# A change to a kernel

A Trainium2 kernel in Tile. Each change is traced through the code before it is run; then its result is given, and at the end why.

## The inputs

The reference program's inputs, by name, type and shape:

~~~text
x: float32 [16, 256, 28, 28]
L0_conv_centroids1: float32 [256, 16, 9]
L0_conv_wsub1: float32 [256, 9, 256]
L0_conv_bn1_gamma: float32 [256]
L0_conv_bn1_beta: float32 [256]
L0_conv_bn1_mean: float32 [256]
L0_conv_bn1_var: float32 [256]
L0_conv_centroids2: float32 [256, 16, 9]
L0_conv_wsub2: float32 [256, 9, 256]
L0_conv_bn2_gamma: float32 [256]
L0_conv_bn2_beta: float32 [256]
L0_conv_bn2_mean: float32 [256]
L0_conv_bn2_var: float32 [256]
L0_conv_se_w1: float32 [256, 16]
L0_conv_se_b1: float32 [16]
L0_conv_se_w2: float32 [16, 256]
L0_conv_se_b2: float32 [256]
~~~

## The kernel

This version passes the check below. Parts that the changes do not touch are left out, as marked.

~~~python
from contextlib import ExitStack
import concourse.bass as bass
import concourse.tile as tile
from concourse import mybir
from concourse.masks import make_block_diagonal
from concourse._compat import with_exitstack
F32 = mybir.dt.float32
I32 = mybir.dt.int32
U32 = mybir.dt.uint32
AF = mybir.ActivationFunctionType
ALU = mybir.AluOpType
AX = mybir.AxisListType
PSUM = bass.MemoryType.PSUM
DRAM = bass.MemoryType.DRAM
P = 128
H = W = 28
HW = H * W
PW = 30
NPAD = PW * PW
RT = 14
N = RT * W
PTW = RT * PW
K = 16
S = 9
NS = 9
NST = 18
GN_EPS = 1e-5
BN_EPS = 1e-5
SHIFT = 75.0
LIM = 1.0e36
CLIM = 64.0
MAPC = 7
HROW = NPAD - 1
NPT = 2
NQ = {"pair": 14, "one": 4}
KO = (8, 4, 5, 6, 7, 0, 1, 2, 3)
BLOCKS = ((0, 0), (0, 1), (1, 1), (1, 0))
SLOTS = {"A11": (0, 0), "A12": (1, 0), "S3": (0, 1), "A22": (1, 1), "S1": None, "S2": None, "S4": None}
PRODUCTS = {
    5: ("A11", 0, KO), 6: ("S1", 0, KO[:3]), 7: ("S1", 0, KO[3:]), 8: ("S3", 1, KO), 9: ("S2", 0, KO),
    10: ("S4", 2, KO), 11: ("A12", 3, KO), 12: ("A22", 0, KO),
}
LAST = {0: (12, 2.05), 1: (8, 2.05), 2: (10, 2.05), 3: (11, 2.9)}
def digits(h):
    g, j = h & 7, h >> 3
    return g >> 1, g & 1, j >> 2, j & 3
def tap_row(s):
    dy, dx = divmod(s, 3)
    return dy + (0, 8, 3)[dx]
BIAS_ROW = 11
def rows_of(m, c, a):
    r, c4, mm = c >> 1, 2 * (c & 1) + a, m & 3
    return r, c4, mm, 16 * r + 4 * mm + c4, 16 * (1 - r) + 4 * mm + c4
# ... lines 54 to 74 left out
):
    nc = tc.nc
    B, C, _ = x.shape
    NB = C // P
    RED = se_w1.shape[1]
    const = ctx.enter_context(tc.tile_pool(name="const", bufs=1))
    dram = ctx.enter_context(tc.tile_pool(name="dram", bufs=1, space=DRAM))
    small = ctx.enter_context(tc.tile_pool(name="small", bufs=2))
    p_ring = ctx.enter_context(tc.tile_pool(name="p_ring", bufs=4, space=PSUM))
    gmat = const.tile([P, P], F32, name="gmat")
    make_block_diagonal(nc, gmat, 8)
    ctx.enter_context(tc.manual_schedule())
    def banks(name):
        return p_ring.tile([P, 2, 512], F32, tag="ps", name=name)
    def bank(name):
        return banks(name)[:, 0, :]
    def view(t, off, dims):
        return bass.AP(t.tensor, t.offset + off, [list(d) for d in dims])
    home1 = [dram.tile([C, 2, HROW], F32, name=f"home1_{b}") for b in range(B)]
    home2 = [dram.tile([C, 2, HROW], F32, name=f"home2_{b}") for b in range(B)]
    home1.append(dram.tile([C, 2, HROW], F32, name="home1_x"))
    home2.append(dram.tile([C, 2, HROW], F32, name="home2_x"))
    d_wd = [dram.tile([P, 1024], F32, name=f"d_wd{l}") for l in range(2)]
    d_cwa = dram.tile([P, 1024], F32, name="d_cwa")
    d_cwb = dram.tile([P, 1024], F32, name="d_cwb")
    d_sk = dram.tile([C, S * K], F32, name="d_sk")
    d_ks = dram.tile([C, S * K], F32, name="d_ks")
    d_wa = dram.tile([2 * C, 4 * C], F32, name="d_wa")
    d_wb = dram.tile([C, C], F32, name="d_wb")
    d_ws = {n: dram.tile([P, NS, P], F32, name=f"d_w{n}") for n in ("S1", "S2", "S3", "S4")}
    d_sc = dram.tile([1, C], F32, name="d_sc")
    d_h0 = dram.tile([C, NPAD], F32, name="d_h0")
    nc.scalar.preload_act_table_set("natural_log_exp_and_others")
    io = ctx.enter_context(tc.tile_pool(name="io", bufs=1))
    wpool = ctx.enter_context(tc.tile_pool(name="wpool", bufs=1))
    epool = ctx.enter_context(tc.tile_pool(name="epool", bufs=6))
    rpool = ctx.enter_context(tc.tile_pool(name="rpool", bufs=2))
    xs = {}
    def load_x(b, spare=False):
        if spare:
            t = epool.tile([P, 4, N], F32, tag="e", name="e").rearrange("p i n -> p (i n)")
            t = t.rearrange("p (b n) -> p b n", b=NB)
        else:
            t = io.tile([P, NB, HW], F32, tag="xt", name="xt")
        nc.sync.dma_start(t, x[b].rearrange("(b p) n -> p b n", p=P))
        xs[b] = t
    def load_x0(k):
        if k == 0:
            xs[0] = io.tile([P, NB, HW], F32, tag="xt", name="xt")
        nc.sync.dma_start(xs[0][:, k], x[0, k * P : (k + 1) * P])
    load_x0(0)
    def load(ap, name, eng=None):
        t = const.tile(list(ap.shape), ap.dtype, name=name)
        (eng or nc.sync).dma_start(t, ap)
        return t
    wts = {}
    def load_wd(l, hh, eng=None):
        t = wpool.tile([P, 4, 4, 32], F32, tag=f"wd{hh}", name=f"wd{hh}")
        src = wd1 if l is None else d_wd[l]
        (eng or nc.sync).dma_start(t.rearrange("p a b c -> p (a b c)"), src[:, 512 * hh : 512 * hh + 512])
        wts["wd", hh] = t
    def load_cw(l, hh, eng=None):
        for n, src in (("cwa", cwa1 if l == 0 else d_cwa), ("cwb", cwb1 if l == 0 else d_cwb)):
            t = wpool.tile([P, 4, 4, 32], F32, tag=f"{n}{hh}", name=f"{n}{hh}")
            (eng or nc.sync).dma_start(t.rearrange("p a b c -> p (a b c)"), src[:, 512 * hh : 512 * hh + 512])
            wts[n, hh] = t
    wl = {n: wpool.tile([P, NS, P], F32, name=f"w_{n}") for n in SLOTS}
    def load_w(l, n, eng=None):
        hh, o = SLOTS[n]
        t = wl[n]
        eng = eng or nc.sync
        if l == 0:
            eng.dma_start(t, ws1[:, NS * hh : NS * hh + NS, o * P : (o + 1) * P])
        else:
            eng.dma_start(t[:, 0:8, :], view(d_wa, hh * 8 * P * C + o * P, [[C, P], [P * C, 8], [1, P]]))
            eng.dma_start(t[:, 8, :], d_wb[hh * P : hh * P + P, o * P : (o + 1) * P])
    def load_s(n):
        nc.sync.dma_start(wl[n], d_ws[n])
    def combine(n):
        a, b, op = {
            "S1": ("S3", "A22", ALU.add), "S2": ("S1", "A11", ALU.subtract),
            "S4": ("A12", "S2", ALU.subtract), "S3": ("A11", "S3", ALU.subtract),
        }[n]
        (nc.gpsimd if n in ("S2", "S4") else nc.vector).tensor_tensor(wl[n], wl[a], wl[b], op)
# ... lines 159 to 163 left out
    load_wd(None, 1)
    load_w(0, "A11")
    vecs = load(vec, "vecs", nc.gpsimd)
    w1_sb = const.tile([P, NB, 2 * RED], F32, name="w1_sb")
    w2_sb = const.tile([2 * RED, P], F32, name="w2_sb")
    b1_sb = const.tile([2 * RED, 1], F32, name="b1_sb")
    halves = const.tile([2 * RED, NB], F32, name="halves")
    nc.gpsimd.memset(halves, 0.0)
    nc.gpsimd.memset(halves[:RED, 0:1], 1.0)
    nc.gpsimd.tensor_scalar(halves[:, 1:2], halves[:, 0:1], -1.0, 1.0, op0=ALU.mult, op1=ALU.add)
    def load_se():
        for k in range(NB):
            nc.sync.dma_start(w1_sb[:, :, k * RED : (k + 1) * RED], se_w1.rearrange("(b p) r -> p b r", p=P))
            nc.sync.dma_start(w2_sb[k * RED : (k + 1) * RED], se_w2[:, k * P : (k + 1) * P])
            nc.sync.dma_start(b1_sb[k * RED : (k + 1) * RED], se_b1.rearrange("(p o) -> p o", o=1))
# ... lines 179 to 184 left out
    pts = [const.tile([P, 8, PTW], F32, name=f"pt{i}") for i in range(NPT)]
    hpads = [io.tile([P, NPAD], F32, tag="pc", name="hpad", bufs=4) for _ in range(NB)]
    xpads = [io.tile([P, NPAD], F32, tag="pc", name="xpad", bufs=4) for _ in range(NB)]
    qs = {
        "pair": [const.tile([P, 2, N], F32, name=f"qp{i}") for i in range(NQ["pair"])],
        "one": [const.tile([P, N], F32, name=f"qo{i}") for i in range(NQ["one"])],
    }
    nc.gpsimd.tensor_scalar(gmat, gmat, 1.0 / 8.0, None, op0=ALU.mult)
    mhalf = const.tile([P, NB], F32, name="mhalf")
    nc.gpsimd.memset(mhalf, -0.5)
    nc.vector.memset(xpads[0], 0.0)
    nc.gpsimd.memset(xpads[1], 0.0)
    def rsqrt(dst, src, eps, n):
        t = small.tile([P, n], F32, name="rs_t")
        nc.gpsimd.tensor_scalar(t, src, eps, None, op0=ALU.add)
        nc.gpsimd.tensor_tensor(dst, t, mhalf[:, :n], ALU.pow)
    nb2_sb = const.tile([P, NB], F32, name="nb2_sb")
    half_sum = const.tile([P, N], F32, name="half_sum")
    wsum = const.tile([P, 8 * B], F32, name="wsum")
    bn = []
    def setup_bn():
        nc.vector.tensor_scalar_mul(nb2_sb, vecs[:, :, 8], -1.0)
        for l in range(2):
            ga, be, mu, va = (vecs[:, :, 4 * l + i] for i in range(4))
            sc = const.tile([P, NB], F32, name=f"bnsc{l}")
            sh = const.tile([P, NB], F32, name=f"bnsh{l}")
            rsqrt(sc, va, BN_EPS, NB)
            nc.vector.tensor_mul(sc, sc, ga)
            nc.vector.tensor_mul(sh, mu, sc)
            nc.vector.tensor_sub(sh, be, sh)
            bn.append((sc, sh))
    cst = const.tile([P, 64], F32, name="cst")
    def center_sq(wf, c0, w, eng=None):
        sq = rpool.tile([P, N], F32, tag="r", name="sq")
        (eng or nc.vector).tensor_mul(sq[:, :w], wf[:, c0 : c0 + w], wf[:, c0 : c0 + w])
        return sq
    def center_add(wf, c0, w, sq):
        ps = bank("sqp")
        nc.tensor.matmul(ps[:, :w], lhsT=nhalf_sb, rhs=sq[:, :w], start=True, stop=True)
        nc.vector.tensor_add(wf[:, c0 : c0 + w], wf[:, c0 : c0 + w], ps[:, :w])
    def center_mean(wf, n, eng=None):
        g = wf.rearrange("p (g k) -> p g k", k=K)
        nc.vector.tensor_reduce(cst[:, : n // K], g, axis=AX.X, op=ALU.add)
        nc.vector.tensor_scalar_mul(cst[:, : n // K], cst[:, : n // K], 1.0 / K)
        (eng or nc.vector).tensor_sub(g, g, cst[:, : n // K].unsqueeze(2).to_broadcast([P, n // K, K]))
    def center(wf, n):
        for c0 in range(0, n, 256):
            center_add(wf, c0, 256, center_sq(wf, c0, 256))
        center_mean(wf, n)
    def keep_wd(hh):
        nc.gpsimd.dma_start(d_wd[0][:, 512 * hh : 512 * hh + 512], wts["wd", hh].rearrange("p a b c -> p (a b c)"))
    nrm = const.tile([P, B + 1, 3, NB], F32, name="nrm")
    gst = {}
    def gn_stats(b, k):
        if k == 0:
            gst[b] = (
                small.tile([P, NB, 2, 6], F32, name="gn_st"),
                small.tile([P, NB, 2], F32, name="gn_mv"),
            )
        st, mv = gst[b]
        for i in range(2):
            nc.vector.bn_stats(st[:, k, i, :], xs[b][:, k, i * (HW // 2) : (i + 1) * (HW // 2)])
        nc.vector.bn_aggr(mv[:, k, :], st[:, k])
    def gn_mean(b, k0=0, n=NB):
        st, mv = gst[b]
        ps = bank("gnp")[:, : 2 * n]
        nc.tensor.matmul(
            ps, lhsT=gmat, rhs=mv[:, k0 : k0 + n].rearrange("p b t -> p (b t)"), start=True, stop=True
        )
        gm = small.tile([P, NB, 2], F32, name="gn_gm")
        nc.vector.tensor_copy(gm[:, :n].rearrange("p b t -> p (b t)"), ps)
        dv = small.tile([P, NB], F32, name="gn_dv")
        nc.vector.tensor_sub(dv[:, :n], mv[:, k0 : k0 + n, 0], ps.rearrange("p (b t) -> p b t", t=2)[:, :, 0])
        nc.vector.tensor_mul(dv[:, :n], dv[:, :n], dv[:, :n])
        gst[b, "m"] = gm, dv
    def gn_var(b, k0=0, n=NB):
        gm, dv = gst.pop((b, "m"))
        ps = bank("gnp")[:, :n]
        nc.tensor.matmul(ps, lhsT=gmat, rhs=dv[:, :n], start=True, stop=True)
        var = small.tile([P, NB], F32, name="gn_var")
        nc.vector.tensor_add(var[:, :n], gm[:, :n, 1], ps)
        mean, rstd, shift = (nrm[:, b, i, k0 : k0 + n] for i in range(3))
        nc.vector.tensor_copy(mean, gm[:, :n, 0])
        rsqrt(rstd, var[:, :n], GN_EPS, n)
        nc.gpsimd.tensor_tensor(shift, mean, rstd, ALU.mult)
        nc.gpsimd.tensor_scalar(shift, shift, -1.0, None, op0=ALU.mult)
    def grid(t):
        return t.rearrange("p (r w) -> p r w", w=PW)
    def gn_apply(b, k):
        nc.scalar.activation(
            grid(xpads[k])[:, 1 : H + 1, 1 : W + 1], xs[b][:, k].rearrange("p (r w) -> p r w", w=W), AF.Identity,
            bias=nrm[:, b, 2, k : k + 1], scale=nrm[:, b, 1, k : k + 1],
        )
    def twice(t):
        return view(t, 0, [t.ap[0], [1, 2], [1, HROW]])
    def to_home1(b, k, half=None):
        if k == NB - 1:
            xs.pop(b)
        p0, p1 = (0, P) if half is None else (64 * half, 64 * half + 64)
        nc.sync.dma_start(home1[b][k * P + p0 : k * P + p1], twice(xpads[k][p0:p1]))
    def patches(u, p, single=None):
        hm = (home1 if u["l"] == 0 else home2)[u["b"]]
        at0 = ((u["hh"] * P + 8 * 8 * p) * 2) * HROW + RT * u["t"] * PW
        pt = u["pt", p]
        for dy in range(3):
            nc.sync.dma_start(
                pt[dy::8, :, : PTW - 2],
                view(hm, at0 + dy * PW, [[HROW, 16], [16 * HROW, 8], [1, PTW - 2]]),
            )
            (single or nc.sync).dma_start(
                pt[3 + dy :: 16, :, : PTW - 2],
                view(hm, at0 + dy * PW + 2, [[2 * HROW, 8], [16 * HROW, 8], [1, PTW - 2]]),
            )
    def logits(u, mm):
# ... lines 299 to 311 left out
    def exps(u, mm):
        eg = epool.tile([P, 4, N], F32, tag="e", name="e")
        for i, bk in enumerate(u.pop(("lg", mm))):
            nc.scalar.activation(eg[:, 2 * i : 2 * i + 2, :], bk[:, :, :N], AF.Exp, scale=2.0)
        u["e", mm] = eg
    def wide_copy(u, mm):
        eg = epool.tile([P, 4, N], F32, tag="e", name="e")
        for i, bk in enumerate(u.pop(("lg", mm))):
            nc.scalar.copy(eg[:, 2 * i : 2 * i + 2, :], bk[:, :, :N])
        u["e", mm] = eg
    def wide_turn(u, mm):
        z = io.tile([P, 4 * N], F32, tag="pb", name="z")
        nc.vector.transpose(z, u["e", mm].rearrange("p i n -> p (i n)"))
        mx = small.tile([P, N // 4], F32, name="mx", bufs=1)
        zk = z.rearrange("p (g k) -> p g k", k=K)
        nc.vector.tensor_reduce(mx, zk, axis=AX.X, op=ALU.max)
        u["z", mm] = z, mx
    def wide_sub(u, mm):
        z, mx = u["z", mm]
        zk = z.rearrange("p (g k) -> p g k", k=K)
        nc.gpsimd.tensor_tensor(zk, zk, mx.unsqueeze(2).to_broadcast([P, N // 4, K]), ALU.subtract)
    def wide_back(u, mm):
        z, _ = u.pop(("z", mm))
        nc.vector.transpose(u["e", mm].rearrange("p i n -> p (i n)"), z)
    def wide_exp(u, mm):
        eg = u["e", mm].rearrange("p i n -> p (i n)")
        nc.scalar.activation(eg, eg, AF.Exp, scale=2.0)
    def num_a(u, mm):
        bs = banks("na")
        es = u["e", mm]
        for i in range(4):
            for r in range(2):
                nc.tensor.matmul(
                    bs[32 * i : 32 * i + 32, r, :N],
                    lhsT=wts["cwa", u["hh"]][64 * r : 64 * r + 64, mm, i, :],
                    rhs=es[64 * r : 64 * r + 64, i, :],
                    start=True, stop=True,
                )
        u["na", mm] = bs
    def num_b(u):
        bs = banks("nb")
        for mm in range(4):
# ... lines 354 to 363 left out
    def split_b(u):
        b0 = u["nb"][:, 0]
        r = rpool.tile([P, N], F32, tag="r", name="r")
        nc.scalar.activation(r, b0[:, :N], AF.Identity, bias=zero, scale=m_hi)
        q = qs["one"][u["qi", 4]]
        nc.scalar.activation(q, b0[:, :N], AF.Identity, bias=zero, scale=m_lo)
        u["r"] = r
        u["q", 8] = q
    def join_b(u):
        b1 = u.pop("nb")[:, 1]
        r, q, w = u["r"], u["q", 8], u["w"]
        nc.vector.scalar_tensor_tensor(
            r, b1[:, :N], m_lo, r, op0=ALU.mult, op1=ALU.add, accum_out=wsum[:, w : w + 1]
        )
        nc.vector.scalar_tensor_tensor(q, b1[:, :N], m_hi, q, op0=ALU.mult, op1=ALU.add)
    def recip_dve(u):
        nc.vector.reciprocal(u["r"], u["r"])
    def mask_of(k):
        if k == 8:
            return [(xx + 16) % 32 for xx in range(32)]
        mm, r = divmod(k, 2)
        return [16 * (1 - r) + 4 * mm + (xx >> 3) for xx in range(32)]
    def spread(u, mm):
        if mm == 4:
            rb = rpool.tile([P, N], F32, tag="rb1", name="rb1", bufs=1)
            nc.vector.stream_shuffle(rb, u["r"], mask_of(8))
        else:
            rb = rpool.tile([P, 2, N], F32, tag="rb", name="rb", bufs=4)
            for r in range(2):
                nc.vector.stream_shuffle(rb[:, r, :], u["r"], mask_of(2 * mm + r))
        u["rb", mm] = rb
    def pair(u, mm):
        return qs["pair"][u["qi", mm]]
    def scale_q(u, mm):
        q = u["q", 8] if mm == 4 else pair(u, mm)
        nc.gpsimd.tensor_tensor(q, q, u.pop(("rb", mm)), ALU.mult)
    def copy_a(u, mm):
        for r in range(2):
            u["q", 2 * mm + r] = pair(u, mm)[:, r, :]
        nc.scalar.copy(pair(u, mm), u.pop(("na", mm))[:, :, :N])
    def scale_a(u, mm):
        rb = u.pop(("rb", mm))
        for r in range(2):
            u["q", 2 * mm + r] = pair(u, mm)[:, r, :]
        nc.vector.tensor_mul(pair(u, mm), u.pop(("na", mm))[:, :, :N], rb)
    accs = {}
    def product(key, us, w, ks, first=True, last=True):
        if first:
            accs[key] = bank("acc")
        for n, k in enumerate(ks):
            nc.tensor.matmul(
                accs[key][:, :N], lhsT=wl[w][:, k, :], rhs=us["q", k],
                start=first and n == 0, stop=last and n == len(ks) - 1,
            )
    def mix(out_u, mm, in0, in1):
        if mm == 4:
            nc.gpsimd.tensor_tensor(out_u["q", 8], in0["q", 8], in1["q", 8], ALU.subtract)
        else:
            nc.gpsimd.tensor_tensor(pair(out_u, mm), pair(in0, mm), pair(in1, mm), ALU.subtract)
    ys = {}
    def region(l, b, o, t):
        if l == 0:
            return grid(hpads[o])[:, 1 + RT * t : 1 + RT * t + RT, 1 : W + 1]
        if (b, o) not in ys:
            ys[b, o] = io.tile([P, HW], F32, tag="pc", name="y", bufs=4)
        return ys[b, o][:, N * t : N * t + N]
    def acc_of(l, key):
        a = accs[key][:, :N]
        return a.rearrange("p (r w) -> p r w", w=W) if l == 0 else a
    def half(l):
        return half_sum.rearrange("p (r w) -> p r w", w=W) if l == 0 else half_sum
    def place(l, b, o):
        return half(l) if o is None else region(l, b, *o)
    def acc_copy(l, b, dst, key):
        nc.scalar.copy(place(l, b, dst), acc_of(l, key))
        accs.pop(key)
    def acc_add(l, b, dst, key, other=(), op=ALU.add, pop=True):
        other = place(l, b, dst if other == () else other)
        if op == ALU.add:
            nc.vector.tensor_tensor(place(l, b, dst), acc_of(l, key), other, op)
        else:
            nc.vector.tensor_tensor(place(l, b, dst), other, acc_of(l, key), op)
        if pop:
            accs.pop(key)
    def reg_add(l, b, dst, a0, a1):
        nc.gpsimd.tensor_tensor(place(l, b, dst), place(l, b, a0), place(l, b, a1), ALU.add)
    def norm_out(l, b, o, t, src=None):
        sc, sh = bn[l]
# ... lines 452 to 455 left out
        else:
            if (b, "sum") not in ys:
                ys[b, "sum"] = small.tile([P, NB, 2], F32, name="ysum")
# ... lines 459 to 462 left out
    def norm_both(b, o):
        sc, sh = bn[1]
        if o == 0:
            ys[b, "sum"] = small.tile([P, NB, 2], F32, name="ysum")
        nc.scalar.activation(
            ys[b, o], ys[b, o], AF.Identity, bias=sh[:, o : o + 1], scale=sc[:, o : o + 1],
            accum_out=ys[b, "sum"][:, o, 0:1],
        )
    idx = {}
    def to_home2(b, o, r, src=None):
        nc.gpsimd.indirect_dma_start(
            out=home2[b].rearrange("c u n -> (c u) n"),
            out_offset=bass.IndirectOffsetOnAxis(ap=idx["col", o, 5 + r][:, 0:1], axis=0),
            in_=(hpads[o] if src is None else src)[:, r : r + HROW], in_offset=None,
        )
    score = const.tile([P, NB], F32, name="score")
    posn = const.tile([P, NB], F32, name="posn")
    csum = const.tile([P, NB], F32, name="csum")
    def code_load(o):
        c2 = io.tile([P, 1568], F32, tag="pb", name="c2")
        nc.sync.dma_start(c2[:, : S * K], sk2[o * P : (o + 1) * P, :])
        idx["c2"] = c2
    def code_spread(o):
        c2 = idx.pop("c2")
        mean = small.tile([P, S], F32, name="cmean")
        g = c2[:, : S * K].rearrange("p (s k) -> p s k", k=K)
        d = c2[:, 256 : 256 + S * K].rearrange("p (s k) -> p s k", k=K)
        nc.vector.tensor_reduce(csum[:, o : o + 1], c2[:, : S * K], axis=AX.X, op=ALU.max)
        nc.vector.tensor_scalar_mul(c2[:, 512 : 512 + S * K], c2[:, : S * K], -1.0)
        m2 = small.tile([P, 1], F32, name="cm2")
        nc.vector.tensor_reduce(m2, c2[:, 512 : 512 + S * K], axis=AX.X, op=ALU.max)
        nc.vector.tensor_max(csum[:, o : o + 1], csum[:, o : o + 1], m2)
        nc.vector.tensor_reduce(mean, g, axis=AX.X, op=ALU.add)
        nc.vector.tensor_scalar_mul(mean, mean, 1.0 / K)
        nc.vector.tensor_sub(d, g, mean.unsqueeze(2).to_broadcast([P, S, K]))
        nc.vector.tensor_scalar_max(c2[:, 256 : 256 + S * K], c2[:, 256 : 256 + S * K], 0.0)
        pk = small.tile([P, K], F32, name="pk")
        nc.vector.tensor_reduce(
            pk, c2[:, 256 : 256 + S * K].rearrange("p (s k) -> p k s", k=K), axis=AX.X, op=ALU.add
        )
        nc.vector.tensor_reduce(posn[:, o : o + 1], pk, axis=AX.X, op=ALU.max)
    def rank_score(o):
        nc.vector.tensor_reduce(score[:, o : o + 1], hpads[o], axis=AX.X, op=ALU.max)
        nc.vector.tensor_mul(score[:, o : o + 1], score[:, o : o + 1], posn[:, o : o + 1])
    def rank_keep(o):
        nc.sync.dma_start(view(d_sc, o * P, [[1, P], [1, 1]]), score[:, o : o + 1])
    def h0_keep(o):
        nc.sync.dma_start(d_h0[o * P : (o + 1) * P, :], hpads[o])
    def rank_row():
        row = io.tile([P, 1568], F32, tag="pb", name="row")
        nc.sync.dma_start(row[:, :C], view(d_sc, 0, [[0, P], [1, C]]))
        nc.sync.dma_start(row[:, C : 3 * C], before)
        idx["row"] = row
    def rank_make(o):
        row = idx["row"]
        eq, gt = row[:, 768:1024], row[:, 1024:1280]
        s = score[:, o : o + 1]
        nc.vector.scalar_tensor_tensor(
            eq, row[:, :C], s, row[:, C * (1 + o) : C * (2 + o)], op0=ALU.is_equal, op1=ALU.mult
        )
        nc.vector.scalar_tensor_tensor(gt, row[:, :C], s, eq, op0=ALU.is_gt, op1=ALU.add)
        rf = small.tile([P, 1], F32, name="rf")
        nc.vector.tensor_reduce(rf, gt, axis=AX.X, op=ALU.add)
        ri = small.tile([P, 1], U32, name="ri", bufs=2)
        nc.vector.tensor_copy(ri, rf)
        idx["rank", o] = ri
    def rank_look(o):
        t = const.tile([P, MAPC], U32, name=f"idx{o}")
        nc.gpsimd.indirect_dma_start(
            out=t, out_offset=None, in_=ids,
            in_offset=bass.IndirectOffsetOnAxis(ap=idx["rank", o][:, 0:1], axis=0),
        )
        idx[o] = t
    def rank_cols(o):
        for col in range(MAPC):
            c = const.tile([P, 1], U32, name=f"col{o}{col}")
            nc.gpsimd.tensor_copy(c, idx[o][:, col : col + 1])
            idx["col", o, col] = c
    def scatter(dst, col, o, src):
        nc.gpsimd.indirect_dma_start(
            out=dst, out_offset=bass.IndirectOffsetOnAxis(ap=idx["col", o, col][:, 0:1], axis=0),
            in_=src, in_offset=None,
        )
    pw = {}
    def stage():
        pw["st"] = io.tile([P, 1568], F32, tag="pb", name="st")
        return pw["st"]
    def h0_load(o):
        nc.sync.dma_start(stage()[:, :NPAD], d_h0[o * P : (o + 1) * P, :])
    def h0_put(o, r):
        to_home2(0, o, r, pw["st"])
    def codes_load(o):
        st = stage()
        nc.sync.dma_start(st[:, : S * K], sk2[o * P : (o + 1) * P, :])
        nc.sync.dma_start(st[:, 256 : 256 + S * K], ks2[o * P : (o + 1) * P, :])
    def codes_put(o, i):
        scatter((d_sk, d_ks)[i], i, o, pw["st"][:, 256 * i : 256 * i + S * K])
    def sub_load(o, part):
        n = 4 * C if part < 2 else C
        nc.sync.dma_start(stage()[:, :n], wsub2[o * P : (o + 1) * P, part * 4 * C : part * 4 * C + n])
    def sub_put(o, part):
        n = 4 * C if part < 2 else C
        scatter(d_wa if part < 2 else d_wb, 2 + part, o, pw["st"][:, :n])
    def prep_wd0():
        st = stage()
        nc.gpsimd.memset(st[:, :512], 0.0)
        for s in range(S):
            nc.sync.dma_start(
                st[tap_row(s) :: 16, :512].rearrange("p (a k) -> p a k", k=K),
                view(d_sk, s * K, [[S * K, 8], [8 * S * K, 32], [1, K]]),
            )
    def prep_wd1():
        st = pw["st"]
        f = st[:, 512:1536].rearrange("p (g a k) -> p g a k", a=2, k=K)
        for a in range(2):
            nc.vector.tensor_scalar(
                f[:, :, a, :], st[:, :512].rearrange("p (g k) -> p g k", k=K),
                m_wd[:, a : a + 1], None, op0=ALU.mult,
            )
    def prep_wd2(part):
        pw["sq"] = center_sq(pw["st"][:, 512:1536], 384 * part, min(384, 1024 - 384 * part), nc.gpsimd)
    def prep_wd3(part):
        center_add(pw["st"][:, 512:1536], 384 * part, min(384, 1024 - 384 * part), pw["sq"])
    def prep_wd4():
        st = pw.pop("st")
        center_mean(st[:, 512:1536], 1024, nc.gpsimd)
        f = st[:, 512:1536].rearrange("p (g n) -> p g n", n=32)
        nc.gpsimd.tensor_sub(f, f, kbias.unsqueeze(1).to_broadcast([P, 32, 32]))
        nc.sync.dma_start(d_wd[1], st[:, 512:1536])
    def prep_cw0():
        st = stage()
        for g in range(8):
            nc.sync.dma_start(
                st[16 * g : 16 * g + 16, : 32 * S].rearrange("p (g s) -> p g s", s=S),
                view(d_ks, g * 32 * S * K, [[S, K], [S * K, 32], [1, S]]),
            )
    def prep_cwa():
        st = pw["st"]
        src = st[:, : 32 * S].rearrange("p (g s) -> p g s", s=S)
        f = st[:, 512:1536].rearrange("p (g n) -> p g n", n=32)
        for c in range(4):
            nc.vector.tensor_scalar(f[:, :, 8 * c : 8 * c + 8], src[:, :, 0:8], m_cw[:, c : c + 1], None, op0=ALU.mult)
        nc.sync.dma_start(d_cwa, st[:, 512:1536])
    def prep_cwb(part):
        st = pw["st"]
        src = st[:, : 32 * S].rearrange("p (m i s) -> p m i s", i=4, s=S)
        f = st[:, 512:1536].rearrange("p (m i n) -> p m i n", i=4, n=32)
        for m in range(2 * part, 2 * part + 2):
            nc.gpsimd.tensor_copy(f[:, m], m_b[:, m % 4, :].unsqueeze(1).to_broadcast([P, 4, 32]))
            nc.gpsimd.tensor_mul(f[:, m], f[:, m], src[:, m, :, 8:9].to_broadcast([P, 4, 32]))
            nc.gpsimd.tensor_add(f[:, m], f[:, m], ones_b[:, m % 4, :].unsqueeze(1).to_broadcast([P, 4, 32]))
        if part == 3:
            pw.pop("st")
            nc.sync.dma_start(d_cwb, st[:, 512:1536])
    def sums_load(k0):
        st = stage()
        n = min(2, NS - k0)
        for hh in range(2):
            for o in range(2):
                at0 = 256 * (2 * hh + o)
                if n == 2:
                    nc.sync.dma_start(
                        st[:, at0 : at0 + 256].rearrange("p (s n) -> p s n", n=P),
                        view(d_wa, (hh * 8 + k0) * P * C + o * P, [[C, P], [P * C, 2], [1, P]]),
                    )
                else:
                    nc.sync.dma_start(st[:, at0 : at0 + P], d_wb[hh * P : hh * P + P, o * P : (o + 1) * P])
    def sums_put(k0):
        st = pw.pop("st")
        n = min(2, NS - k0)
        f = {w: st[:, 256 * i : 256 * i + P * n] for i, w in enumerate(("A11", "A21", "A12", "A22", "S1"))}
        for dst, a, b, op in (
            ("S1", "A21", "A22", ALU.add), ("A21", "A11", "A21", ALU.subtract),
            ("A22", "S1", "A11", ALU.subtract), ("A12", "A12", "A22", ALU.subtract),
        ):
            nc.gpsimd.tensor_tensor(f[dst], f[a], f[b], op)
        for n0, w in (("S1", "S1"), ("S3", "A21"), ("S2", "A22"), ("S4", "A12")):
            nc.sync.dma_start(d_ws[n0][:, k0 : k0 + n, :], f[w].rearrange("p (s n) -> p s n", n=P))
    se = {}
    def se_hidden(b):
        ysum = ys[b, "sum"]
        ps = bank("sep")[: 2 * RED, :1]
# ... lines 645 to 650 left out
        hid = small.tile([2 * RED, 1], F32, name="se_hid")
        nc.scalar.activation(hid, ps, AF.Relu, bias=b1_sb, scale=1.0 / HW)
        se[b] = small.tile([2 * RED, NB], F32, name="se_hh")
        nc.scalar.activation(se[b], halves, AF.Copy, scale=hid)
    def se_gate(b):
        ps = bank("sep")[:, :NB]
        nc.tensor.matmul(ps, lhsT=w2_sb, rhs=se[b], start=True, stop=True)
        gt = small.tile([P, NB], F32, name="se_gt")
        for k in range(NB):
            nc.scalar.activation(
                gt[:, k : k + 1], ps[:, k : k + 1], AF.Exp, bias=nb2_sb[:, k : k + 1], scale=-1.0
            )
        nc.vector.tensor_scalar_add(gt, gt, 1.0)
        nc.vector.reciprocal(gt, gt)
        se[b] = gt
    def finish_gate(b, k):
        y = ys[b, k]
        nc.scalar.activation(y, y, AF.Copy, scale=se[b][:, k : k + 1])
    def finish_norm(b, k):
        if k == 0:
            if b == B - 1:
                ys[b, "t"] = epool.tile([P, 4, N], F32, tag="e", name="xn").rearrange("p i n -> p (i n)")
            else:
                ys[b, "t"] = io.tile([P, 1568], F32, tag="pb", name="xn")
        nc.scalar.activation(
            ys[b, "t"][:, HW * k : HW * k + HW], xs[b][:, k], AF.Identity,
            bias=nrm[:, b, 2, k : k + 1], scale=nrm[:, b, 1, k : k + 1],
        )
    def finish_sum(b, k):
        nc.gpsimd.tensor_tensor(ys[b, k], ys[b, k], ys[b, "t"][:, HW * k : HW * k + HW], ALU.add)
        if k == NB - 1:
            ys.pop((b, "t"))
    def finish_relu(b, k):
        nc.scalar.activation(ys[b, k], ys[b, k], AF.Relu)
    def finish_add(b, k):
        nc.gpsimd.tensor_tensor(ys[b, k], ys[b, k], xs[b][:, k], ALU.add)
    def finish_fast(b, k):
        y = ys[b, k]
        t = ys[b, "t"][:, HW * k : HW * k + HW]
        nc.vector.scalar_tensor_tensor(y, y, se[b][:, k : k + 1], t, op0=ALU.mult, op1=ALU.add)
        if k == NB - 1:
            ys.pop((b, "t"))
        nc.vector.scalar_tensor_tensor(y, y, 0.0, xs[b][:, k], op0=ALU.max, op1=ALU.add)
    def store(b, k, dst=None, eng=None):
        (eng or nc.sync).dma_start(out[b, k * P : (k + 1) * P, :] if dst is None else dst, ys.pop((b, k)))
        if k == NB - 1:
            se.pop(b)
            xs.pop(b)
            ys.pop((b, "sum"))
    fl = const.tile([P, 4], F32, name="fl")
    fi = const.tile([1, 1], I32, name="fi")
    def flags():
        ok = epool.tile([P, 4, N], F32, tag="e", name="ok").rearrange("p i n -> p (i n)")
        ok = ok[:, : 16 * B].rearrange("p (a n) -> p a n", a=2)
        nc.vector.tensor_scalar(ok[:, 0], wsum, LIM, None, op0=ALU.is_le)
        nc.vector.tensor_scalar(ok[:, 1], wsum, 0.0, None, op0=ALU.is_ge)
        nc.vector.tensor_reduce(fl[:, 0:1], ok.rearrange("p a n -> p (a n)"), axis=AX.X, op=ALU.min)
        nc.vector.tensor_scalar(fl[:, 0:1], fl[:, 0:1], -1.0, 1.0, op0=ALU.mult, op1=ALU.add)
        nc.vector.tensor_reduce(fl[:, 2:3], csum, axis=AX.X, op=ALU.max)
        nc.vector.tensor_scalar(fl[:, 2:3], fl[:, 2:3], CLIM, None, op0=ALU.is_gt)
        nc.vector.tensor_add(fl[:, 0:1], fl[:, 0:1], fl[:, 2:3])
        nc.vector.memset(fl[:, 3:4], 1.0)
    def flag_sum():
        ps = bank("flp")[:, :1]
        nc.tensor.matmul(ps[0:1], lhsT=fl[:, 3:4], rhs=fl[:, 0:1], start=True, stop=True)
        nc.vector.tensor_copy(fi, ps[0:1])
    jobs = {}
    def at(cl, sub, f, *a, **kw):
        jobs.setdefault((cl, sub), []).append((f, a, kw))
    blocks = []
    for l in range(2):
        for b in range(B):
            for r, (hh, t) in enumerate(BLOCKS):
                blocks.append({"l": l, "b": b, "t": t, "hh": hh, "r": r})
    homes = []
    for j, u in enumerate(blocks):
        gi, g = 8 * (j // 4), 2 * j
        for mm in range(5):
            kind = "one" if mm == 4 else "pair"
            homes.append(((g + 3, 1.1) if 2 <= mm < 4 else (g + 2, 1.4), 1, j, mm, kind))
            homes.append(((gi + LAST[u["r"]][0], LAST[u["r"]][1]), 0, j, mm, kind))
    free = {kind: list(range(n)) for kind, n in NQ.items()}
    for _, alloc, j, mm, kind in sorted(homes):
        if alloc:
            blocks[j]["qi", mm] = free[kind].pop(0)
        else:
            free[kind].append(blocks[j]["qi", mm])
    for j, u in enumerate(blocks):
        g = 2 * j
        u["w"] = j
        wide = u["l"] == 1 and u["hh"] == 0
        for p in range(2):
            u["pt", p] = pts[p]
            at(g + p - NPT, 0.5, patches, u, p, nc.gpsimd if 0 < g + p < 5 else None)
            for q in range(2):
                mm = 2 * p + q
                at(g + p, 0.1 + 0.1 * q, logits, u, mm)
                if wide and mm == 0:
                    at(g, 0.12, wide_copy, u, mm)
                    at(g, 0.9, wide_turn, u, mm)
                    at(g, 0.95, wide_sub, u, mm)
                    at(g + 1, 0.3, wide_back, u, mm)
                    at(g + 1, 0.9, wide_exp, u, mm)
                else:
                    at(g + p, 0.12 + 0.1 * q, exps, u, mm)
        h = g + 2 if j else 1
        at(h, 1.3, num_b, u)
        at(h, 1.4, split_b, u)
        at(h, 1.5, join_b, u)
        at(h, 1.6, recip_dve, u)
        at(h, 1.7, spread, u, 4)
        at(h, 1.71, scale_q, u, 4)
        for mm in range(2):
            at(h, 1.35, num_a, u, mm)
            at(h, 1.45, copy_a, u, mm)
            at(h + 1, 1.8 + 0.01 * mm, spread, u, mm)
            at(h + 1, 1.8 + 0.01 * mm, scale_q, u, mm)
        for mm in range(2, 4):
            at(*((h, 1.8) if mm == 2 else (h + 1, 0.05)), spread, u, mm)
            at(h + 1, 1.0, num_a, u, mm)
            at(h + 1, 1.1, scale_a, u, mm)
    for l in range(2):
        for b in range(B):
            n = l * B + b
            g = 8 * n
            us = blocks[4 * n : 4 * n + 4]
            for c, (w, r, ks) in PRODUCTS.items():
                at(g + c - (c == 5 and n == 0), 2.0, product, (n, c), us[r], w, ks)
            for mm in (4, 2, 3, 0, 1):
                at(g + 5, 2.5, mix, us[0], mm, us[1], us[0])
                at(g + 7, 2.5 if mm < 2 else 1.75, mix, us[1], mm, us[2], us[1])
                at(*((g + 7, 2.6) if n < B - 1 else (g + 8, 1.0)), mix, us[0], mm, us[2], us[0])
                at(g + 10, 1.0, mix, us[0], mm, us[0], us[3])
            c11, c12, c21, c22 = (0, 0), (0, 1), (1, 0), (1, 1)
            at(g + (6 if n else 5), 0.0, acc_copy, l, b, c11, (n, 5))
            at(g + 7, 0.0, acc_copy, l, b, None, (n, 6))
            at(g + 8, 0.0, acc_add, l, b, None, (n, 7))
            at(g + 9, 0.0, acc_add, l, b, c21, (n, 8), c11)
            at(g + 10, 0.0, acc_add, l, b, c22, (n, 9), c11, pop=False)
            at(g + 10, 0.01, acc_add, l, b, c21, (n, 9))
            at(g + 10, 0.05, reg_add, l, b, c12, c22, None)
            at(g + 10, 0.06, reg_add, l, b, c22, c21, None)
            at(g + 11, 0.0, acc_add, l, b, c12, (n, 10))
            at(g + 12, 0.0, acc_add, l, b, c11, (n, 11))
            at(g + 13, 0.0, acc_add, l, b, c21, (n, 12), op=ALU.subtract)
            if l == 0 or b == B - 1:
                at(g + 11, 1.9, norm_out, l, b, *c12)
                at(g + 11, 1.91, norm_out, l, b, *c22)
                at(g + 12, 0.3, norm_out, l, b, *c11)
                at(g + 13, 0.3, norm_out, l, b, *c21)
            else:
                for o in range(NB):
                    at(g + 12 + o, 0.3, norm_both, b, o)
            if l == 0:
                for o in range(2):
                    if b == 0:
                        at(g + 12 + o, 0.35, rank_score, o)
                        at(g + 12 + o, 0.6, rank_keep, o)
                        at(g + 12 + 2 * o, 0.65, h0_keep, o)
                    else:
                        for r in range(2):
                            at(g + 12 + o + (o and r), (1.72, 2.9)[r] if o == 0 else (1.805, 2.9)[r], to_home2, b, o, r)
                if b + 1 < B:
                    at(*((g - 1, 2.6) if b else (3, 1.66)), load_x, b + 1)
                    for q in range(NB):
                        at(g + (1 + q if b else 5), 0.3, gn_stats, b + 1, q)
                    at(g + (3 if b else 5), 2.1, gn_mean, b + 1)
                    at(*((g + 4, 2.1) if b else (6, 0.25)), gn_var, b + 1)
                    for q in range(NB):
                        at(*((g + 5, 0.9) if b else (6, 0.3)), gn_apply, b + 1, q)
                        at(*((g + 5, 1.9) if b else (6, 0.4)), to_home1, b + 1, q)
            else:
                last = b == B - 1
                at(*((g + 11, 0.6) if last else (g + 13, 2.6)), load_x, b, last)
                at(g + 13, 2.1, se_hidden, b)
                at(g + 14, 1.05 if last else 2.1, se_gate, b)
                for q in range(NB):
                    at(*((g + 12, 0.4) if last else (g + 19, 0.9)), finish_norm, b, q)
                    if not last:
                        at(g + 19, 0.91, finish_gate, b, q)
                        at(g + 20, 0.05, finish_sum, b, q)
                        at(g + 20, 0.9, finish_relu, b, q)
                        at(g + 21, 0.05, finish_add, b, q)
                        at(g + 21, 0.06, store, b, q)
                    else:
                        at(g + 14, 1.92, finish_fast, b, q)
                        at(g + 14, 1.92, store, b, q)
                if b == B - 1:
                    at(g + 11, 0.65, flags)
                    at(g + 12, 2.9, flag_sum)
    at(4, 0.6, load_cw, 0, 1)
    at(3, 1.65, load_w, 0, "S3")
    at(3, 1.65, load_w, 0, "A22")
    at(6, 0.6, load_w, 0, "A12")
    for c, sub, m in ((5, 1.96, "S1"), (6, 1.96, "S3"), (7, 2.65, "S2"), (8, 1.96, "S4")):
        at(c, sub, combine, m)
    for hh in range(2):
        at(6, 2.7, keep_wd, hh)
    for o in range(2):
        at(8 + 2 * o, 0.6, code_load, o)
        at(9 + 2 * o, 1.9, code_spread, o)
    at(14, 0.7, rank_row)
    for o in range(2):
        at(15 + o, 1.9, rank_make, o)
        at(17, 1.805, rank_look, o)
    for o in range(2):
        at(18 + o, 2.7, rank_cols, o)
        at(20 + 2 * o, 0.6, h0_load, o)
        for r in range(2):
            at(*(((21, 1.77), (21, 1.808)), ((23, 2.7), (25, 1.78)))[o][r], h0_put, o, r)
        at(32 + 2 * o, 0.6, codes_load, o)
        for i in range(2):
            at(33 + 2 * o, 1.78 if o == i == 0 else 1.805, codes_put, o, i)
        for part in range(3):
            c = 36 + 6 * o + 2 * part
            at(c, 0.6, sub_load, o, part)
            at(c + 1, (1.77, 2.7, 1.78, 1.805)[(3 * o + part) % 4 if o == 0 else (3, 0, 1)[part]], sub_put, o, part)
    at(49, 0.6, prep_wd0)
    at(51, 0.3, prep_wd1)
    for part in range(3):
        at(51 + 2 * part, 1.9, prep_wd2, part)
        at(52 + 2 * part, 2.1, prep_wd3, part)
    at(59, 1.9, prep_wd4)
    at(60, 0.6, prep_cw0)
    at(61, 1.9, prep_cwa)
    for part in range(4):
        at((67, 68, 75, 76)[part], 2.3, prep_cwb, part)
    at(92, 2.3, load_se)
    for n in range(5):
        at(82 + 8 * n, 0.6, sums_load, 2 * n)
        at(83 + 8 * n, 2.3, sums_put, 2 * n)
    g = 8 * B
# ... lines 883 to 885 left out
    at(g + 2, 2.2, load_cw, 1, 1)
    at(g - 2, 2.2, load_w, 1, "A11")
    at(g, 0.6, load_s, "S1")
    at(g + 1, 0.6, load_s, "S3")
    at(g + 2, 0.6, load_s, "S2")
    at(g + 3, 0.6, load_s, "S4")
    at(g + 4, 0.6, load_w, 1, "A12")
    at(g + 5, 0.6, load_w, 1, "A22")
    def norm0(k):
        gn_stats(0, k)
        gn_mean(0, k, 1)
        gn_var(0, k, 1)
        gn_apply(0, k)
    def flat_wd(hh):
        return wts["wd", hh].rearrange("p a b c -> p (a b c)")
    squares = []
    def center_wd1(part):
        wf = flat_wd(1)
        if part == 0:
            squares.extend(center_sq(wf, c0, 256) for c0 in (0, 256))
        else:
            for c0 in (0, 256):
                center_add(wf, c0, 256, squares[c0 // 256])
            center_mean(wf, 512)
    nc.vector.memset(pts[0][:, :4], 1.0)
    nc.scalar.activation(
        pts[1], xpads[0][:, :PTW].unsqueeze(1).to_broadcast([P, 8, PTW]), AF.Identity, bias=1.0, scale=1.0
    )
    norm0(0)
    for i in range(2):
        to_home1(0, 0, i)
    nc.vector.memset(pts[0][:, 4:], 1.0)
    center(flat_wd(0), 512)
    norm0(1)
    at(-0.5, 0.7, to_home1, 0, 1)
    at(-0.4, 0.7, center_wd1, 0)
    at(1, 1.25, center_wd1, 1)
    at(1, 1.96, setup_bn)
    for t in hpads:
        at(1, 1.95, nc.gpsimd.memset, t, 0.0)
    for key in sorted(jobs):
        for f, a, kw in jobs[key]:
            f(*a, **kw)
    rv = nc.values_load(fi[0:1, 0:1], min_val=0, max_val=2 * P, skip_runtime_bounds_check_because="a sum of flags")
    with tc.If(rv > 0):
        with tc.For_i(0, B, 1) as it:
            t = io.tile([P, NB, HW], F32, tag="xt", name="xt")
            nc.gpsimd.dma_start(t, x[bass.ds(it, 1)].rearrange("o (b p) n -> p (o b) n", p=P))
            xs[B] = t
            hpads[:] = [io.tile([P, NPAD], F32, tag="pc", name="hpad", bufs=4) for _ in range(NB)]
            xpads[:] = [io.tile([P, NPAD], F32, tag="pc", name="xpad", bufs=4) for _ in range(NB)]
            for hp in hpads + xpads:
                nc.vector.memset(hp, 0.0)
            for k in range(NB):
                gn_stats(B, k)
            gn_mean(B)
            gn_var(B)
            for k in range(NB):
                gn_apply(B, k)
                nc.gpsimd.dma_start(home1[B][k * P : (k + 1) * P], twice(xpads[k]))
            for l in range(2):
                for hh in range(2):
                    load_wd(l, hh)
                    load_cw(l, hh)
                for n, at0 in SLOTS.items():
                    if at0:
                        load_w(l, n)
                for t2 in range(2):
                    us = []
                    for hh in range(2):
# ... lines 956 to 959 left out
                        for mm in range(4):
                            if mm % 2 == 0:
                                u["pt", mm // 2] = pts[mm // 2]
                                patches(u, mm // 2)
                            logits(u, mm)
                            wide_copy(u, mm)
# ... lines 966 to 972 left out
                        recip_dve(u)
                        spread(u, 4)
                        scale_q(u, 4)
                        for mm in range(4):
                            spread(u, mm)
                            num_a(u, mm)
                            scale_a(u, mm)
                    for o in range(2):
                        names = ("A11", "A12") if o == 0 else ("S3", "A22")
                        for hh in range(2):
                            product("g", us[hh], names[hh], range(NS), hh == 0, hh == 1)
                        norm_out(l, B, o, t2, acc_of(l, "g"))
                        accs.pop("g")
                if l == 0:
# ... lines 987 to 996 left out
_NAMES = ("L0_conv_centroids", "L0_conv_wsub")
# ... lines 998 to 1010 left out
    before = np.zeros((P, 2, ch), np.float32)
    for c0 in range(ch):
        i, a, m, c = digits(c0)
        r, c4, mm, rn, rs = rows_of(m, c, a)
# ... lines 1015 to 1056 left out
def kernel(**inputs):
# ... lines 1058 to 1063 left out
    args = [nc.dram_tensor(n, a.shape, _mybir.dt.from_np(a.dtype), kind="ExternalInput").ap() for n, a in arrays.items()]
    flat = arrays["in_x"].shape
    args.append(nc.dram_tensor("out_0_dram", flat, _mybir.dt.float32, kind="ExternalOutput").ap())
# ... lines 1067 to 1071 left out
~~~

## The check

Each version is built for the chip and then run in the instruction-level simulator with its race detector on. The run must end, and the outputs must be finite and agree with the reference within bounds. A version can fail by a data race, a semaphore race, a deadlock, NaN or inf, wrong values, a read of memory that it has not written, or a refusal by the build. The simulator fills memory that was never written with NaN and refuses most reads of bytes that still belong to an earlier tile. Tile gives a tile its slot at its first write; tiles of one tag take their slots in the order in which the code first writes them, while other ready work may be reordered; a deadlock over slots is found when the kernel is built. The race detector takes semaphore waits and drains, with what follows from them, as order. Queue order serves between TensorE's matmuls and transposes, except in the row-tile case below; on another engine it does not order a compute instruction's write after an earlier compute instruction's read, whatever the distance. It also counts as data races, when nothing orders them, two engines on one PSUM bank and 32-partition quadrant, reads included; two matmuls from different row tiles of one tiling mode into one bank and quadrant; and two Pool instructions in which different Q7 cores both read or both write the same 16 partitions, the cores being counted from each operand's start partition. A wait on an engine's compute instruction covers its earlier compute instructions. Most reads of SBUF or PSUM bytes last written under another tensor's name are refused, padding included.

## Change 1, to the kernel above

~~~diff
--- before.py
+++ after.py
@@ -255,7 +255,8 @@
         nc.vector.tensor_copy(gm[:, :n].rearrange("p b t -> p (b t)"), ps)
         dv = small.tile([P, NB], F32, name="gn_dv")
         nc.vector.tensor_sub(dv[:, :n], mv[:, k0 : k0 + n, 0], ps.rearrange("p (b t) -> p b t", t=2)[:, :, 0])
-        nc.vector.tensor_mul(dv[:, :n], dv[:, :n], dv[:, :n])
+        for i in range(n):
+            nc.vector.tensor_scalar_mul(dv[:, i : i + 1], dv[:, i : i + 1], dv[:, i : i + 1])
         gst[b, "m"] = gm, dv
     def gn_var(b, k0=0, n=NB):
         gm, dv = gst.pop((b, "m"))
@@ -491,7 +492,7 @@
         nc.vector.tensor_scalar_mul(c2[:, 512 : 512 + S * K], c2[:, : S * K], -1.0)
         m2 = small.tile([P, 1], F32, name="cm2")
         nc.vector.tensor_reduce(m2, c2[:, 512 : 512 + S * K], axis=AX.X, op=ALU.max)
-        nc.vector.tensor_max(csum[:, o : o + 1], csum[:, o : o + 1], m2)
+        nc.vector.tensor_scalar_max(csum[:, o : o + 1], csum[:, o : o + 1], m2[:, 0:1])
         nc.vector.tensor_reduce(mean, g, axis=AX.X, op=ALU.add)
         nc.vector.tensor_scalar_mul(mean, mean, 1.0 / K)
         nc.vector.tensor_sub(d, g, mean.unsqueeze(2).to_broadcast([P, S, K]))
@@ -503,9 +504,14 @@
         nc.vector.tensor_reduce(posn[:, o : o + 1], pk, axis=AX.X, op=ALU.max)
     def rank_score(o):
         nc.vector.tensor_reduce(score[:, o : o + 1], hpads[o], axis=AX.X, op=ALU.max)
-        nc.vector.tensor_mul(score[:, o : o + 1], score[:, o : o + 1], posn[:, o : o + 1])
+        nc.vector.tensor_scalar_mul(score[:, o : o + 1], score[:, o : o + 1], posn[:, o : o + 1])
+        wide = small.tile([P, 32], F32, name="score_w")
+        nc.vector.tensor_copy(wide, score[:, o : o + 1].to_broadcast([P, 32]))
+        turned = small.tile([P, 32], F32, name="score_t")
+        nc.vector.transpose(turned, wide)
+        idx["turned", o] = turned
     def rank_keep(o):
-        nc.sync.dma_start(view(d_sc, o * P, [[1, P], [1, 1]]), score[:, o : o + 1])
+        nc.sync.dma_start(view(d_sc, o * P, [[32, 4], [1, 32]]), idx["turned", o][::32, :])
     def h0_keep(o):
         nc.sync.dma_start(d_h0[o * P : (o + 1) * P, :], hpads[o])
     def rank_row():
@@ -515,12 +521,14 @@
         idx["row"] = row
     def rank_make(o):
         row = idx["row"]
-        eq, gt = row[:, 768:1024], row[:, 1024:1280]
+        eq, gt = row[:, 768:1024], (row[:, 1024:1280] if o else row[:, 1280:1536])
         s = score[:, o : o + 1]
-        nc.vector.scalar_tensor_tensor(
-            eq, row[:, :C], s, row[:, C * (1 + o) : C * (2 + o)], op0=ALU.is_equal, op1=ALU.mult
-        )
-        nc.vector.scalar_tensor_tensor(gt, row[:, :C], s, eq, op0=ALU.is_gt, op1=ALU.add)
+        nc.vector.tensor_scalar(eq, row[:, :C], s, None, op0=ALU.is_equal)
+        nc.vector.tensor_scalar(gt, row[:, :C], s, None, op0=ALU.is_gt)
+        nc.gpsimd.tensor_tensor(eq, eq, row[:, C * (1 + o) : C * (2 + o)], ALU.mult)
+        nc.gpsimd.tensor_tensor(gt, gt, eq, ALU.add)
+    def rank_sum(o):
+        gt = idx["row"][:, 1024:1280] if o else idx["row"][:, 1280:1536]
         rf = small.tile([P, 1], F32, name="rf")
         nc.vector.tensor_reduce(rf, gt, axis=AX.X, op=ALU.add)
         ri = small.tile([P, 1], U32, name="ri", bufs=2)
@@ -741,7 +749,7 @@
         wide = u["l"] == 1 and u["hh"] == 0
         for p in range(2):
             u["pt", p] = pts[p]
-            at(g + p - NPT, 0.5, patches, u, p, nc.gpsimd if 0 < g + p < 5 else None)
+            at(g + p - NPT, 0.5, patches, u, p, nc.gpsimd if g + p == 1 else None)
             for q in range(2):
                 mm = 2 * p + q
                 at(g + p, 0.1 + 0.1 * q, logits, u, mm)
@@ -761,10 +769,15 @@
         at(h, 1.7, spread, u, 4)
         at(h, 1.71, scale_q, u, 4)
         for mm in range(2):
-            at(h, 1.35, num_a, u, mm)
-            at(h, 1.45, copy_a, u, mm)
-            at(h + 1, 1.8 + 0.01 * mm, spread, u, mm)
-            at(h + 1, 1.8 + 0.01 * mm, scale_q, u, mm)
+            if j < 2:
+                at(h + 1, 0.06, spread, u, mm)
+                at(h + 1, 0.07 if j else 1.01, num_a, u, mm)
+                at(h + 1, 0.08 if j else 1.11, scale_a, u, mm)
+            else:
+                at(h, 1.35, num_a, u, mm)
+                at(h, 1.45, copy_a, u, mm)
+                at(h + 1, 1.8 + 0.01 * mm, spread, u, mm)
+                at(h + 1, 1.8 + 0.01 * mm, scale_q, u, mm)
         for mm in range(2, 4):
             at(*((h, 1.8) if mm == 2 else (h + 1, 0.05)), spread, u, mm)
             at(h + 1, 1.0, num_a, u, mm)
@@ -796,17 +809,17 @@
             if l == 0 or b == B - 1:
                 at(g + 11, 1.9, norm_out, l, b, *c12)
                 at(g + 11, 1.91, norm_out, l, b, *c22)
-                at(g + 12, 0.3, norm_out, l, b, *c11)
+                at(g + 12, 1.46, norm_out, l, b, *c11)
                 at(g + 13, 0.3, norm_out, l, b, *c21)
             else:
                 for o in range(NB):
-                    at(g + 12 + o, 0.3, norm_both, b, o)
+                    at(g + 12 + o, 0.3 if o else 1.46, norm_both, b, o)
             if l == 0:
                 for o in range(2):
                     if b == 0:
-                        at(g + 12 + o, 0.35, rank_score, o)
-                        at(g + 12 + o, 0.6, rank_keep, o)
-                        at(g + 12 + 2 * o, 0.65, h0_keep, o)
+                        at(g + 12 + o, 0.35 if o else 1.91, rank_score, o)
+                        at(g + 12 + o, 0.6 if o else 1.92, rank_keep, o)
+                        at(g + 12 + 2 * o, 0.65 if o else 1.93, h0_keep, o)
                     else:
                         for r in range(2):
                             at(g + 12 + o + (o and r), (1.72, 2.9)[r] if o == 0 else (1.805, 2.9)[r], to_home2, b, o, r)
@@ -829,7 +842,7 @@
                     if not last:
                         at(g + 19, 0.91, finish_gate, b, q)
                         at(g + 20, 0.05, finish_sum, b, q)
-                        at(g + 20, 0.9, finish_relu, b, q)
+                        at(g + 20, 1.46, finish_relu, b, q)
                         at(g + 21, 0.05, finish_add, b, q)
                         at(g + 21, 0.06, store, b, q)
                     else:
@@ -839,8 +852,8 @@
                     at(g + 11, 0.65, flags)
                     at(g + 12, 2.9, flag_sum)
     at(4, 0.6, load_cw, 0, 1)
-    at(3, 1.65, load_w, 0, "S3")
-    at(3, 1.65, load_w, 0, "A22")
+    at(2, 1.65, load_w, 0, "S3")
+    at(2, 1.65, load_w, 0, "A22")
     at(6, 0.6, load_w, 0, "A12")
     for c, sub, m in ((5, 1.96, "S1"), (6, 1.96, "S3"), (7, 2.65, "S2"), (8, 1.96, "S4")):
         at(c, sub, combine, m)
@@ -852,6 +865,7 @@
     at(14, 0.7, rank_row)
     for o in range(2):
         at(15 + o, 1.9, rank_make, o)
+        at(16 + o, 1.7, rank_sum, o)
         at(17, 1.805, rank_look, o)
     for o in range(2):
         at(18 + o, 2.7, rank_cols, o)
@@ -920,9 +934,9 @@
     at(-0.5, 0.7, to_home1, 0, 1)
     at(-0.4, 0.7, center_wd1, 0)
     at(1, 1.25, center_wd1, 1)
-    at(1, 1.96, setup_bn)
+    at(-0.45, 0.7, setup_bn)
     for t in hpads:
-        at(1, 1.95, nc.gpsimd.memset, t, 0.0)
+        at(-0.45, 0.8, nc.gpsimd.memset, t, 0.0)
     for key in sorted(jobs):
         for f, a, kw in jobs[key]:
             f(*a, **kw)
~~~

### Trace

1. The diff in order.
 - gn_mean squares `dv` column by column with a pointer scalar.
 - code_spread takes `csum` max with `m2[:, 0:1]` as scalar.
 - rank_score multiplies by a scalar, then fills the new small tiles `score_w` and `score_t` ([128,32], bufs 2) through a transpose. rank_keep stores 4 rows of 32 to `d_sc`.
 - rank_make gives `gt` columns per `o`, splits its ops between VectorE and Pool, and rank_sum is split off.
 - patches use the gpsimd queue only for g + p = 1.
 - Blocks j = 0, 1 take mm 0, 1 through spread, num_a, scale_a at h + 1 (tags rb, ps, e).
 - norm_out c11 and norm_both o = 0 move to 1.46. rank_score(0), rank_keep(0), h0_keep(0) move to 1.91 to 1.93, finish_relu to 1.46.
 - The loads of S3 and A22 move to 2, setup_bn and the hpads memsets to -0.45.

2. gn_mean. Each `tensor_scalar_mul(dv[:, i : i + 1], ...)` has input, scalar and output on one [128,1] fp32 column. It depends on the preceding `tensor_sub`; the Trainium skill warns that on VectorE a statistic read as scalar by the next op can be stale without a semaphore. Tile tracks the overlap of `dv` columns and emits that wait. For n = 1 one trip runs, for n = 2 two on disjoint columns, and gn_var reads `dv[:, :n]`. The `csum`/`m2` maximum has the same shape and the same dependency. Both give the old values.

3. Does the transposed store keep the score order? `wide[p, j]` = score[p] for 32 columns. VectorE transposes 32×32 blocks, so `turned[32q, j]` = wide[32q + j, 0] = score[32q + j]. `idx["turned", o][::32, :]` takes partitions 0, 32, 64, 96; the target `[[32, 4], [1, 32]]` at o·128 puts them at o·128 + 32q + j. That is the old layout, and `wide` and `turned` are wholly written first. Two tags times two bufs times 128 B is 512 B per partition, small growth.

4. Times of the scores for b = 0. `hpads[0]` is c11 and c12; c12 is normalised at (11, 1.9), c11 now at (12, 1.46), and rank_score(0) reads at (12, 1.91). For o = 1, c22 is at (11, 1.91), c21 at (13, 0.3), rank_score(1) at (13, 0.35). `posn` comes from code_spread at (9, 1.9) and (11, 1.9). rank_keep runs at (12, 1.92) and (13, 0.6), before rank_row at (14, 0.7). h0_keep(0) at (12, 1.93) precedes image 1's overwrite of c11 at (14, 0.0). Closed for b = 0.

5. The same c11 move for other images: to_home2(b, 0, 0) is at (g+12, 1.72), after 1.46. Between (g+12, 0.0) and 1.46 only acc_add of (n, 11) touches c11; the later acc_add at g+13 takes c21 alone. For layer 1, norm_both(0) still precedes norm_both(1) at (g+13, 0.3), so `ys[b, "sum"]` is created first, and se_hidden is at (g+13, 2.1). For the last image part of norm_out is not printed, but finish_norm at (g+12, 0.4) reads xs and nrm, not ys.

6. Rank arithmetic. The row tile has 1568 columns: scores 0:256, `before` 256:768, eq 768:1024, gt 1024:1280 for o = 1 and 1280:1536 for o = 0. eq is equality times before, and gt adds greater-than: the old formula. rank_make(0) is at (15, 1.9), rank_sum(0) at (16, 1.7), rank_make(1) at (16, 1.9), rank_sum(1) at (17, 1.7), and rank_look at (17, 1.805). The second VectorE write of eq follows Pool's reads of eq, a cross-engine overlap that Tile covers. The two Pool ops both start at partition 0, so each core keeps its own 16 partitions, and their operands are all SBUF. The next pb tile is h0_load at (20, 0.6), after the last use of row.

7. Does the rb tag overflow? Block 0, h = 1: mm 2 at (1, 1.8), mm 3 at (2, 0.05), mm 0 and 1 at (2, 0.06) make four, exactly `bufs=4`. They are read at (2, 1.1) and (2, 1.11). Block 1 starts at (4, 1.8), again four by (5, 0.06), with mm 0, 1 read at 0.08 and mm 2, 3 at 1.1. Block 2 starts at (6, 1.8). No fifth is live.

8. PSUM tag ps has 4 slots of two banks. At (2, 1.0) num_a takes two for mm 2, 3, and at (2, 1.01) two for mm 0, 1: all four. Is another one held? nb of block 0 is last read by join_b at (1, 1.5), the logits of clock 2 by exps at 0.22, and the first product is at (4, 2.0). Nothing else is first written between 1.0 and 1.11, so scale_a frees all four without a cycle. At (5, 0.07) two are taken; the accumulator of (0, 5) is released by acc_copy at (5, 0.0), and scale_a at 0.08 comes before logits at 0.1.

9. The e tag, 6 slots, now held longer. Block 0 takes four at clocks 0 and 1, block 1 two at clock 2. The seventh at (3, 0.12) needs block 0 mm 2, freed by num_a at (2, 1.0). The ninth and tenth at clock 4 take block 0 mm 0 and 1, freed at (2, 1.01). The eleventh at (5, 0.12) needs block 1 mm 0: num_a at (5, 0.07) is earlier. The thirteenth at (6, 0.12) needs block 1 mm 2, read at (5, 1.0). No cycle over slots.

10. The q tiles: the homes table places blocks 0 and 1 in fresh indices, before any reuse. scale_a writes `pair(u, mm)` and sets `u["q", ...]`. Block 0 is ready at (2, 1.11) for the product at (4, 2.0), block 1's mm 0, 1 at (5, 0.08) and its mm 2, 3 at (5, 1.1) for mix at (5, 2.5). Product of na and rb equals the old copy and scale. The reciprocal in `u["r"]` is done at (1, 1.6) and (4, 1.6), before the spreads; the next block's r reaches its slot only after.

11. Queue and setup moves. Patches at (0, 0.5) and on follow the logits that read the same pts in code, so the sync queue waits only for earlier work. S3 and A22 have no reader before combine at (5, 1.96). setup_bn needs vecs, mhalf and rs_t, all set before the jobs run; `bn` is used from clock 11. The hpads memsets still precede acc_copy at (5, 0.0), and each of the four pc tiles has its own slot. finish_relu at 1.46 lies between finish_sum (0.05) and finish_add (g+21, 0.05).

12. Every suspicion closes on printed lines. The riskiest new access is the first write of the eleventh e tile at (5, 0.12), closed by `at(h + 1, 0.07 if j else 1.01, num_a, u, mm)`; next is the full use of the four PSUM slots at clock 2, closed by scale_a at 1.1 and 1.11. The forecast is that the version will pass.

Verdict before the run: it passes the check (chance of passing: 89 in 100).

### Result

The version passed the check. It also gave the right result on a Trainium2 chip.

## Why change 1 passed

A near version deadlocked:

~~~text
DeadlockException: Deadlock detected!
Tile e_738 (needed by I-739, InstActivation from kernel.py::316) is waiting for a slot of tag 'e' (without tag= or offset=, a tile's tag is its name) of pool 'epool' (bufs=6); all of that tag's slots are held by e_481, e_502, e_571, e_592, e_621, e_642.
Tile na_776 (needed by I-777, InstMatmult from kernel.py::345) is waiting for a slot of tag 'ps' of pool 'p_ring' (bufs=4); all of that tag's slots are held by lg_720, lg_729, lg_741, lg_750.
If the tiles on a line above must be live at the same time, raise bufs= for their tag or give some of them another tag.
  line 1081, in kernel: with _tile.TileContext(nc) as tc:
~~~

From that version to this one:

~~~diff
--- before.py
+++ after.py
@@ -772,6 +772,6 @@
             if j < 2:
                 at(h + 1, 0.06, spread, u, mm)
-                at(h + 1, 1.01, num_a, u, mm)
-                at(h + 1, 1.11, scale_a, u, mm)
+                at(h + 1, 0.07 if j else 1.01, num_a, u, mm)
+                at(h + 1, 0.08 if j else 1.11, scale_a, u, mm)
             else:
                 at(h, 1.35, num_a, u, mm)
~~~

The change is most exposed where block 1's `num_a` for mm 0, 1 moves from (4, 1.35) to clock 5. It now runs in the clock whose logits take all four slots of `ps`.

The `e` tag has six slots. Block 0 uses four tiles, block 1 four, block 2 two at clock 4. The eleventh, for block 2's `exps` at (5, 0.12), needs the slot of block 1's mm 0, whose reader is `num_a`. The line `at(h + 1, 0.07 if j else 1.01, num_a, u, mm)` puts that reader before the logits at 0.1, and `scale_a` at 0.08 frees its `ps` tiles.

The near version had both at 1.01 and 1.11. Its message shows the ring: `e_738`, needed by an activation, waits for `e` slots, while `na_776` waits for `ps` slots all held by four `lg` tiles. Likely these are clock 5's logits, two tiles per mm; their `exps` cannot run without `e_738`, and the `num_a` that would free `e` cannot get a slot. The rule is from the check: tiles of a tag take slots in the order the code writes them.

Block 0 may stay at 1.01: its `num_a` is at (2, 1.01), before the seventh `e` tile at (3, 0.12). This version ran right on the chip; the near one gave no program.

The trace in hindsight. No step's conclusion that bears on the result is false. Step 12's `Every suspicion closes on printed lines` claims too much, since steps 5, 8 and 9 lean on lines left out, and step 11 counts `rs_t` as set before the jobs run, while `rsqrt` makes and writes it in each call. Step 9 decided it: `num_a at (5, 0.07) is earlier` names the very slot that the near version lacked, and step 8 supplies the `ps` half. Neither step says what would happen at 1.01. Steps 8 and 9 rest partly on the left-out `logits` and `num_b`; the message's four `lg` tiles agree with two per mm. Step 5 says itself that `norm_out` is only partly printed. The pass settles for the simulator the doubts on the transposed score store, the `gt` columns and the moved `norm_out`; the chip run gave the right result as well.

To carry over. When a reader is moved later in a slot-limited schedule, list the holders of both its input tag and its output tag at the new time. Check that no tile first written earlier waits for a slot which only that reader frees.
